# Tensor-product message passing on a graph with layer-normalised node features

A Trainium2 kernel in raw Bass, and a series of changes to it. Each change is traced through the code, then its result is given.

The kernel first passes over 98 blocks of 512 nodes: vector normalises, scalar applies the relu, tensor transposes and multiplies by the node weights, vector adds the result to x, and sync stores the rows, with each engine running its stages at fixed lags. During that pass pool splits the edge attributes into three bfloat16 parts, which tensor transposes and sync stores to DRAM. A second pass over 98 edge blocks gathers destination features, forms products with the replicated edge attributes, contracts them in PSUM banks 4 and 5, turns them into messages, merges repeated sources, and scatters with accumulation into `out`. Most working buffers have two slots chosen by block parity, and the node pass uses rings of 14 slots. Ordering between engines comes from explicit semaphores, and so does most ordering between dependent instructions of one engine; accumulating matmuls follow one another in queue order.

## The inputs

The reference program's inputs, by name, type and shape:

~~~text
x: float32 [50000, 160]
src: int32 [50000]
dst: int32 [50000]
edge_attr_32: float32 [50000, 32]
node_vec1: float32 [50000, 1]
L0_gnn_W1: float32 [64, 8, 64]
L0_gnn_W2: float32 [32, 8, 64]
L0_gnn_W3: float32 [64, 8, 32]
L0_gnn_W4: float32 [32, 8, 32]
L0_gnn_Wm: float32 [160, 160]
L0_gnn_bm: float32 [160]
L0_gnn_Wu: float32 [320, 160]
L0_gnn_bu: float32 [160]
~~~

## The kernel

This version passes the check below.

~~~python
import concourse.bass as bass
from concourse import mybir
from contextlib import ExitStack
F32 = mybir.dt.float32
BF16 = mybir.dt.bfloat16
I32 = mybir.dt.int32
ALU = mybir.AluOpType
ACT = mybir.ActivationFunctionType
N = 50000
S0, V0 = 64, 32
D = S0 + 3 * V0
EB = 8
DE = EB + 3 * EB
EPS = 1e-5
P = 128
G = 4
T = -(-N // (P * G)) * G
NB = T // G
NPAD = P * T
TAIL = N - (P - 1) * T
SPLIT = 112
RING = 14
RING2 = RING // 2
NB2 = NB // 2
FULL2 = TAIL // (2 * G)
assert NB % RING == 0 and TAIL % (2 * G) == 0
SRC_ROW = 3 * DE
KE = 112
STEPS = 6
EV0, EV1, OWNERS, EV2, ES0, ES1 = range(STEPS)
EV = (EV0, EV1, EV2)
REPS = {ES0: (0,), ES1: (1,), OWNERS: (8,), EV0: (2, 3), EV1: (4, 5), EV2: (6, 7)}
CHUNKS = {ES0: 5, ES1: 5, OWNERS: 0, EV0: 4, EV1: 4, EV2: 4}
FIRST = [sum(CHUNKS[v] for v in range(u)) for u in range(STEPS)]
PRODUCTS = sum(CHUNKS.values())
XS, XV, Y3 = 0, 2, 5
OPERANDS = 7
BY_DMA = ((XS, 0), (XS + 1, V0), (XV, S0))
AUX_STEP = {1: 0, 3: 1, 4: 2, 5: 3}
AUX = 4
CONTRACT = {OWNERS: EV0, EV2: EV1, ES0: EV2, ES1: ES0}
MD_STEP = {1: (2, 3), 3: (1, 0), 4: (1, 1), 5: (1, 2)}
W = G * P
DUMP = N
assert TAIL % G == 0 and NPAD >= N + P and S0 == 2 * V0 and P == 4 * V0
class At:
    def __init__(self, i, u):
        self.g = i * RING + u
        self.slot = u % RING
        self.slot2 = self.slot // 2
        self.par = u % 2
        self.turn = i + u // RING
def after(k, n):
    return not isinstance(k, int) or k >= n
def pass_over_nodes(engine, *stages):
    for u in range(RING):
        for stage, lag in stages:
            if u >= lag:
                stage(At(0, u - lag))
    with engine.Fori(1, NB // RING) as i:
        for u in range(RING):
            for stage, lag in stages:
                stage(At(i, u - lag))
    for u in range(max(lag for _, lag in stages)):
        for stage, lag in stages:
            if u < lag:
                stage(At(NB // RING - 1, RING + u - lag))
def tp_message_passing(nc, x, src, dst, e, w1, w2, w3, w4, wm, bm, wu, bu, out):
    ctx = ExitStack()
    with ctx:
        def sb(name, shape, dt):
            return ctx.enter_context(nc.sbuf_tensor(name, shape, dt))
        def sem(name):
            return ctx.enter_context(nc.semaphore(name))
        h_dram = nc.dram_tensor("h_dram", (NPAD, D), F32, kind="Internal").ap()
        et_dram = nc.dram_tensor("et_dram", (NB * KE, W), BF16, kind="Internal").ap()
        ident = sb("ident", [P, P], F32)
        ident_b = sb("ident_b", [P, P], BF16)
        upto = sb("upto", [P, P], F32)
        pick = sb("pick", [KE, DE], BF16)
        rep = sb("rep", [KE, 9, P], BF16)
        sum_b = sb("sum_b", [P, V0], F32)
        dump_row = sb("dump_row", [P, 1], F32)
        w1c = sb("w1c", [P, 2, 2, S0], F32)
        w2c = sb("w2c", [P, 2, S0], F32)
        w4c = sb("w4c", [P, 2, V0], F32)
        w3c = sb("w3c", [P, 2, P], F32)
        wma = sb("wma", [P, D], F32)
        wmb = sb("wmb", [P, D], F32)
        wmta = sb("wmta", [P, 2, P], F32)
        wmtb = sb("wmtb", [P, 2, P], F32)
        wub = sb("wub", [P, 2, D], F32)
        wfa = sb("wfa", [P, D], F32)
        wfb = sb("wfb", [P, D], F32)
        wta = sb("wta", [P, D], F32)
        wtb = sb("wtb", [P, D], F32)
        perm_a = sb("perm_a", [P, D], F32)
        perm_b = sb("perm_b", [V0, D], F32)
        src_i = sb("src_i", [P, NB, G], I32)
        dst_i = sb("dst_i", [P, NB, G], I32)
        part_i = sb("part_i", [P, 2, NB, G], I32)
        src_f = sb("src_f", [P, NB, 2, G], F32)
        src_b = sb("src_b", [P, NB, 2, G], BF16)
        prod = sb("prod", [P, 2, PRODUCTS, W], F32)
        prod_flat = prod[:, :, :, :].rearrange("p a b c -> p (a b c)")
        ring_cols = RING * G * D
        x_s, h_s = (prod_flat[:, n * ring_cols:(n + 1) * ring_cols].rearrange("p (r g d) -> p r g d", r=RING, g=G)
                    for n in range(2))
        z_s = prod_flat[:, 2 * ring_cols:2 * ring_cols + 2 * G * D].rearrange("p (q g d) -> p q g d", q=2, g=G)
        e_at = 2 * ring_cols + 2 * G * D
        e_s = prod_flat[:, e_at:e_at + RING * G * DE].rearrange("p (r g d) -> p r g d", r=RING, g=G)
        ep_s = sb("ep_s", [P, 2, G, KE], BF16)
        er_s = sb("er_s", [P, 2, G, DE], F32)
        et_w = sb("et_w", [KE, RING, W], BF16)
        stats = sb("stats", [P, 2, G, 6], F32)
        mv = sb("mv", [P, 2, G, 2], F32)
        std = sb("std", [P, 2, G], F32)
        rstd = sb("rstd", [P, 2, G], F32)
        eps = sb("eps", [P, 1], F32)
        hta = sb("hta", [P, 2, W], F32)
        htb = sb("htb", [P, 2, W], F32)
        et = sb("et", [KE, 2, W], BF16)
        hg = sb("hg", [P, 2, G, D], F32)
        operand = sb("operand", [P, 2, OPERANDS, W], F32)
        ht_raw = sb("ht_raw", [P, W], F32)
        tpa = sb("tpa", [P, W], F32)
        tpb = sb("tpb", [P, W], F32)
        same = sb("same", [P, 2, G, P], F32)
        count = sb("count", [P, G], F32)
        shift = sb("shift", [P, G], F32)
        row_f = sb("row_f", [P, 2, G], F32)
        m_s = sb("m_s", [P, G, D], F32)
        dd_s = sb("dd_s", [P, 2, G, D], F32)
        dst_slot = sb("dst_slot", [P, 2, G], I32)
        srcf_slot = sb("srcf_slot", [P, 2, 2, G], F32)
        row_slot = sb("row_slot", [P, 2, G], I32)
        ps = ctx.enter_context(nc.psum_tensor("ps", [P, 8, W], F32))
        def pair_of(u):
            n = 2 * (u % 2)
            return ps[:, n:n + 2, :]
        n_et = ps[0:KE, 7, 0:W // 2].bitcast(BF16)
        s_wuload = sem("node_weights_loaded")
        s_wload = sem("weights_loaded")
        s_iload = sem("indices_loaded")
        s_const = sem("pool_constants")
        s_zero = sem("weights_zeroed")
        s_pad = sem("indices_padded")
        s_prep = sem("vector_prep")
        s_wt = sem("node_weights_ready")
        s_scaled = sem("tensor_product_weights_ready")
        s_wt_ps = sem("weights_transposed")
        s_wt_sb = sem("weights_copied")
        s_tables = sem("tables_ready")
        s_passed = sem("pool_waits_passed")
        s_passed_v = sem("vector_waits_passed")
        s_x = [sem(f"x_loaded{q}") for q in range(RING2)]
        s_e = [sem(f"e_loaded{q}") for q in range(RING2)]
        s_stat = sem("node_stats")
        s_var = sem("node_variance")
        s_std = sem("node_deviation")
        s_rstd = sem("node_inverse_deviation")
        s_z = sem("node_normalised")
        s_h = sem("node_relu")
        s_ht_ps = sem("node_transposed")
        s_ht = sem("node_transposed_copied")
        s_base_ps = sem("node_product")
        s_base = sem("node_base")
        s_split = sem("edge_split_chain")
        s_ep = sem("edge_split")
        s_et_ps = sem("edge_transposed")
        s_et = sem("edge_transposed_copied")
        s_hst = [sem(f"h_stored{q}") for q in range(RING2)]
        s_bst = [sem(f"base_stored{q}") for q in range(RING2)]
        s_est = [sem(f"et_stored{q}") for q in range(RING2)]
        s_etl = [sem(f"et_loaded{q}") for q in range(2)]
        s_dslot = sem("dst_slot_ready")
        s_mslot = sem("src_slots_ready")
        s_gath = [sem(f"h_gathered{q}") for q in range(2)]
        s_rep = sem("edge_replicated")
        s_prod = sem("products_ready")
        s_vsum = sem("vector_products_added")
        s_contr = sem("products_contracted")
        s_oper = [sem(f"operands_replicated{q}") for q in range(2)]
        s_aux = sem("aux_in_psum")
        s_auxc = sem("aux_copied")
        s_tp = sem("tensor_product_copied")
        s_md = sem("messages_in_psum")
        s_mdc = sem("messages_copied")
        s_shift = sem("vector_row_shift")
        s_same = sem("same_source_ready")
        s_rows = sem("row_numbers_ready")
        s_scat = sem("scattered")
        def by_partition(ap):
            return ap.rearrange("(p t) c -> p (t c)", t=T)
        def full_columns(ap, width):
            return bass.AP(tensor=ap.tensor, offset=0, ap=[[T * width, P], [1, TAIL * width]])
        def pair(view, width, j):
            return view[:, bass.ds(j * (2 * G * width), 2 * G * width)]
        def slots(buf, q):
            return buf[:, 2 * q:2 * q + 2].rearrange("p a g c -> p (a g c)")
        n_wload = [0]
        def ld(engine, dst_ap, src_ap):
            engine.dma_start(dst_ap, src_ap).then_inc(s_wload, 16)
            n_wload[0] += 16
        def rows_in_order(dst_a, dst_b, mat):
            vec = mat[S0:D, :].rearrange("(c i) n -> c i n", i=3)
            return ((dst_a[0:S0, :], mat[0:S0, :]), (dst_a[S0:S0 + V0, :], vec[:, 0, :]),
                    (dst_a[S0 + V0:P, :], vec[:, 1, :]), (dst_b[0:V0, :], vec[:, 2, :]))
        block = ctx.enter_context(nc.Block())
        @block.sync
        def _(sp):
            inputs = ((x_s, x, D, s_x), (e_s, e, DE, s_e))
            def load(j, q, full, turn=0):
                if after(turn, 1):
                    sp.wait_ge(s_bst[q], turn * 16)
                for buf, ap, width, s in inputs:
                    if full:
                        sp.dma_start(slots(buf, q), pair(full_columns(ap, width), width, j)).then_inc(s[q], 16)
                        sp.sem_inc(s[q], 16)
                    else:
                        head = by_partition(ap[0:(P - 1) * T, :])
                        for p0, p1 in ((0, SPLIT), (SPLIT, P - 1)):
                            sp.dma_start(slots(buf, q)[p0:p1], pair(head[p0:p1], width, j)).then_inc(s[q], 16)
            def store(j, q):
                sp.wait_ge(s_h, j * 2 + 2)
                sp.dma_start(pair(by_partition(h_dram), D, j), slots(h_s, q)).then_inc(s_hst[q], 16)
                sp.wait_ge(s_et, j * 2 + 2)
                sp.dma_start(et_dram.rearrange("(b k) w -> k b w", k=KE)[:, bass.ds(j * 2, 2), :],
                             et_w[:, 2 * q:2 * q + 2, :]).then_inc(s_est[q], 16)
                sp.wait_ge(s_base, j * 2 + 2)
                sp.dma_start(pair(by_partition(out), D, j), slots(x_s, q)).then_inc(s_bst[q], 16)
            def load_product_weights():
                for r in range(4):
                    rows_r = slice(V0 * r, V0 * (r + 1))
                    for j in range(2):
                        ld(sp, w1c[rows_r, j, :, :], w1[:, 4 * j + r, :].rearrange("(h a) c -> a h c", h=2))
                    ld(sp, w2c[rows_r, :, :], w2.rearrange("a (j r) c -> r a j c", r=4)[r])
                    ld(sp, w4c[rows_r, :, :], w4.rearrange("a (j r) c -> r a j c", r=4)[r])
            def load_message_weights():
                ld(sp, w3c[0:S0, :, :], w3.rearrange("a (j b) c -> a j (b c)", j=2))
                for to, rows in rows_in_order(wma, wmb, wm):
                    ld(sp, to, rows)
                ld(sp, wmb[V0:V0 + 1, :], bm.rearrange("(o n) -> o n", o=1))
                ld(sp, wmb[S0:P, :], wm[0:S0, :])
                ld(sp, wub[:, 0, :], wu[D:D + P, :])
                ld(sp, wub[0:D - P, 1, :], wu[D + P:2 * D, :])
            AHEAD = 4
            load(0, 0, True)
            for table, flat in ((src_i, src), (dst_i, dst)):
                if table is src_i:
                    sp.wait_ge(s_pad, 1)
                v = table[:, :, :].rearrange("p b g -> p (b g)")
                head = flat[0:(P - 1) * T].rearrange("(p t) -> p t", t=T)
                sp.dma_start(v[0:SPLIT, :], head[0:SPLIT, :]).then_inc(s_iload, 16)
                sp.dma_start(v[SPLIT:P - 1, :], head[SPLIT:P - 1, :]).then_inc(s_iload, 16)
                sp.dma_start(v[P - 1:P, 0:TAIL], flat[(P - 1) * T:N].rearrange("(p t) -> p t", p=1)).then_inc(s_iload, 16)
            for j in range(1, AHEAD):
                load(j, j, True)
            for j in range(RING2):
                load(j + AHEAD, (j + AHEAD) % RING2, True, (j + AHEAD) // RING2)
                store(j, j)
                if j == 1:
                    load_product_weights()
                if j == 4:
                    sp.wait_ge(s_zero, 2)
                    load_message_weights()
            with sp.Fori(1, 3) as i:
                for q in range(RING2):
                    load(i * RING2 + (q + AHEAD), (q + AHEAD) % RING2, True, i + (q + AHEAD) // RING2)
                    store(i * RING2 + q, q)
            for j in range(3 * RING2, 4 * RING2):
                load(j + AHEAD, (j + AHEAD) % RING2, j + AHEAD < FULL2, (j + AHEAD) // RING2)
                store(j, j % RING2)
            with sp.Fori(4, 6) as i:
                for q in range(RING2):
                    load(i * RING2 + (q + AHEAD), (q + AHEAD) % RING2, False, i + (q + AHEAD) // RING2)
                    store(i * RING2 + q, q)
            for j in range(6 * RING2, NB2):
                if j + AHEAD < NB2:
                    load(j + AHEAD, (j + AHEAD) % RING2, False, (j + AHEAD) // RING2)
                store(j, j % RING2)
            for q in range(RING2):
                sp.wait_ge(s_est[q], 16 * (NB // RING))
            def load_et(k, q):
                sp.dma_start(et[:, q, :], et_dram[bass.ds(k * KE, KE), :]).then_inc(s_etl[q], 16)
            def replicate_operands(k, q):
                sp.wait_ge(s_auxc, k * AUX + 1)
                for slot, row in BY_DMA:
                    for r in range(4):
                        sp.dma_start(operand[V0 * r:V0 * (r + 1), q, slot, :],
                                     ht_raw[row:row + V0, :]).then_inc(s_oper[q], 16)
            load_et(0, 0)
            load_et(1, 1)
            replicate_operands(0, 0)
            replicate_operands(1, 1)
            with sp.Fori(1, NB // 2) as i:
                for q in range(2):
                    k = i * 2 + q
                    sp.wait_ge(s_rep, (k - 2) * STEPS + STEPS)
                    load_et(k, q)
                    replicate_operands(k, q)
        @block.gpsimd
        def _(pool):
            pool.memset(ident[:, :], 0.0).then_inc(s_const, 1)
            pool.memset(ident_b[:, :], 0.0).then_inc(s_const, 1)
            pool.memset(pick[:, :], 0.0).then_inc(s_const, 1)
            pool.memset(sum_b[:, :], 0.0).then_inc(s_const, 1)
            pool.memset(upto[:, :], 1.0).then_inc(s_const, 1)
            pool.iota(dump_row[:, :], [[0, 1]], base=DUMP, channel_multiplier=1,
                      allow_small_or_imprecise_dtypes=True).then_inc(s_const, 1)
            pool.wait_ge(s_const, 6)
            for m in (ident, ident_b):
                pool.affine_select(out=m[:, :], in_=m[:, :], compare_op=ALU.not_equal, fill=1.0, base=0,
                                   pattern=[[-1, P]], channel_multiplier=1).then_inc(s_const, 1)
            pool.affine_select(out=upto[:, :], in_=upto[:, :], compare_op=ALU.is_ge, fill=0.0, base=0,
                               pattern=[[-1, P]], channel_multiplier=1).then_inc(s_const, 1)
            for n in range(3):
                pool.affine_select(out=pick[:, :], in_=pick[:, :], compare_op=ALU.not_equal, fill=1.0, base=-DE * n,
                                   pattern=[[-1, DE]], channel_multiplier=1).then_inc(s_const, 1)
                pool.wait_ge(s_const, 10 + n)
            for n in range(4):
                pool.affine_select(out=sum_b[:, :], in_=sum_b[:, :], compare_op=ALU.not_equal, fill=1.0, base=-V0 * n,
                                   pattern=[[-1, V0]], channel_multiplier=1).then_inc(s_const, 1)
                pool.wait_ge(s_const, 13 + n)
            def wait(s, value):
                pool.wait_ge(s, value)
                pool.sem_inc(s_passed, 1)
            def split(b):
                def link(ins, n):
                    ins.then_inc(s_split, 1)
                    wait(s_split, b.g * 4 + n)
                wait(s_e[b.slot2], (b.turn + 1) * 32)
                if after(b.g, 2):
                    wait(s_et_ps, b.g - 1)
                part = ep_s[:, b.par, :, 0:3 * DE].rearrange("p g (n d) -> p g n d", n=3)
                rest, e_in = er_s[:, b.par], e_s[:, b.slot]
                pool.tensor_copy(ep_s[:, b.par, :, SRC_ROW:SRC_ROW + 2],
                                 src_b[:, bass.ds(b.g, 1)].rearrange("p b n g -> p (b g) n"))
                link(pool.tensor_copy(part[:, :, 0, :], e_in), 1)
                link(pool.tensor_tensor(rest, e_in, part[:, :, 0, :], ALU.subtract), 2)
                link(pool.tensor_copy(part[:, :, 1, :], rest), 3)
                link(pool.tensor_tensor(rest, rest, part[:, :, 1, :], ALU.subtract), 4)
                pool.tensor_copy(part[:, :, 2, :], rest).then_inc(s_ep, 1)
            pool.wait_ge(s_tables, 1)
            pass_over_nodes(pool, (split, 0))
            def gather(k, q, t):
                pool.indirect_dma_start(
                    out=hg[:, q, t, :], out_offset=None, in_=h_dram,
                    in_offset=bass.IndirectOffsetOnAxis(ap=dst_slot[:, q, t:t + 1], axis=0),
                ).then_inc(s_gath[q], 16)
            def scatter(k, q, t):
                if t in (0, 2):
                    wait(s_mdc, k * 4 + 3 + t // 2)
                if after(k, 1) or t > 0:
                    wait(s_scat, k * (G * 16) + t * 16)
                pool.indirect_dma_start(
                    out=out, out_offset=bass.IndirectOffsetOnAxis(ap=row_slot[:, q, t:t + 1], axis=0),
                    in_=dd_s[:, q, t, :], in_offset=None, compute_op=ALU.add,
                ).then_inc(s_scat, 16)
            def add_products(k, q, i3):
                wait(s_prod, k * STEPS + EV[i3] + 1)
                f = FIRST[EV[i3]] + 2
                pool.tensor_tensor(prod[:, q, f, :], prod[:, q, f, :], prod[:, q, f + 1, :], ALU.add).then_inc(s_vsum, 1)
            for q in range(RING2):
                pool.wait_ge(s_hst[q], 16 * (NB // RING))
            for k in range(2):
                wait(s_dslot, k + 1)
                for t in range(G):
                    gather(k, k, t)
            for q in range(RING2):
                pool.wait_ge(s_bst[q], 16 * (NB // RING))
            def edge_block(k, q, with_gather=True, with_products=True):
                if with_gather:
                    wait(s_aux, k * AUX + 2)
                    wait(s_dslot, k + 3)
                if after(k, 2):
                    wait(s_rows, k - 1)
                for t in range(G):
                    if with_gather:
                        gather(k + 2, q, t)
                    if with_products and t >= 1:
                        add_products(k, q, t - 1)
                    if after(k, 2):
                        scatter(k - 2, q, t)
            for k in range(4):
                edge_block(k, k % 2)
            with pool.Fori(2, NB // 2 - 1) as i:
                for q in range(2):
                    edge_block(i * 2 + q, q)
            for k in range(NB - 2, NB + 2):
                edge_block(k, k % 2, with_gather=False, with_products=k < NB)
            pool.wait_ge(s_scat, NB * G * 16)
        @block.scalar
        def _(act):
            act.wait_ge(s_zero, 1)
            for to, rows in rows_in_order(wta, wtb, wu[0:D, :]):
                act.dma_start(to, rows).then_inc(s_wuload, 16)
            act.dma_start(wtb[V0:V0 + 1, :], bu.rearrange("(o n) -> o n", o=1)).then_inc(s_wuload, 16)
            def deviation(b):
                act.wait_ge(s_var, b.g + 1)
                if after(b.g, 2):
                    act.wait_ge(s_rstd, b.g - 1)
                nc.scalar.activation(std[:, b.par, :], mv[:, b.par, :, 1], ACT.Sqrt, bias=eps[:, 0:1],
                                     scale=1.0).then_inc(s_std, 1)
            def relu(b):
                act.wait_ge(s_z, b.g + 1)
                if after(b.g, RING):
                    act.wait_ge(s_hst[b.slot2], b.turn * 16)
                nc.scalar.activation(h_s[:, b.slot, :, 0:S0], z_s[:, b.par, :, 0:S0], ACT.Relu)
                nc.scalar.activation(h_s[:, b.slot, :, S0:D].rearrange("p g (i c) -> p g i c", i=3),
                                     z_s[:, b.par, :, S0:D].rearrange("p g (c i) -> p g i c", i=3),
                                     ACT.Relu).then_inc(s_h, 1)
            def copy_transposed(b):
                act.wait_ge(s_ht_ps, b.g + 1)
                if after(b.g, 2):
                    act.wait_ge(s_base_ps, b.g - 1)
                nc.scalar.activation(hta[:, b.par, :], ps[:, b.par, :], ACT.Copy)
                nc.scalar.activation(htb[0:V0, b.par, :], ps[0:V0, 2, :], ACT.Copy).then_inc(s_ht, 1)
                act.wait_ge(s_et_ps, b.g + 1)
                if after(b.g, RING):
                    act.wait_ge(s_est[b.slot2], b.turn * 16)
                nc.scalar.activation(et_w[:, b.slot, :], n_et, ACT.Copy).then_inc(s_et, 1)
            pass_over_nodes(act, (deviation, 0), (copy_transposed, 2), (relu, 1))
            act.wait_ge(s_wt_ps, 1)
            nc.scalar.activation(wmta[:, :, :], ps[:, 0, 0:2 * P].rearrange("p (a b) -> p a b", a=2), ACT.Copy)
            nc.scalar.activation(wmtb[0:V0, :, :], ps[0:V0, 1, 0:2 * P].rearrange("p (a b) -> p a b", a=2),
                                 ACT.Copy).then_inc(s_wt_sb, 1)
            act.wait_ge(s_wt_ps, 2)
            nc.scalar.activation(wfa[:, :], ps[:, 2, 0:D], ACT.Copy)
            nc.scalar.activation(wfb[:, :], ps[:, 3, 0:D], ACT.Copy).then_inc(s_wt_sb, 1)
            act.wait_ge(s_tables, 1)
            act.wait_ge(s_iload, 96)
            def slot_dst(k, q):
                nc.scalar.activation(dst_slot[:, q, :], dst_i[:, bass.ds(k, 1), :].rearrange("p b g -> p (b g)"),
                                     ACT.Copy).then_inc(s_dslot, 1)
            def slot_src(k, q):
                nc.scalar.activation(srcf_slot[:, q].rearrange("p a g -> p (a g)"),
                                     src_f[:, bass.ds(k, 1)].rearrange("p b a g -> p (b a g)"),
                                     ACT.Copy).then_inc(s_mslot, 1)
            def copy_aux(k, q, n, turn):
                act.wait_ge(s_aux, k * AUX + n + 1)
                if n == 0:
                    if after(k, 1):
                        act.wait_ge(s_oper[1 - q], (turn + 1) * (4 * len(BY_DMA) * 16))
                    if after(k, 2):
                        act.wait_ge(s_prod, (k - 1) * STEPS)
                    nc.scalar.activation(ht_raw[:, :], ps[:, 6, :], ACT.Copy).then_inc(s_auxc, 1)
                elif n == 1:
                    for r in range(4):
                        last = nc.scalar.activation(operand[V0 * r:V0 * (r + 1), q, XV + 2, :], ps[0:V0, 6, :], ACT.Copy)
                    last.then_inc(s_auxc, 1)
                else:
                    nc.scalar.activation(operand[:, q, Y3 + n - 2, :], ps[:, 6, :], ACT.Copy).then_inc(s_auxc, 1)
            def copy_v1(k, q):
                act.wait_ge(s_auxc, k * AUX + 1)
                for r in range(4):
                    nc.scalar.activation(operand[V0 * r:V0 * (r + 1), q, XV + 1, :], ht_raw[S0 + V0:P, :], ACT.Copy)
            def copy_md(k, q, n):
                act.wait_ge(s_md, k * 4 + n + 1)
                if n == 2 and after(k, 2):
                    act.wait_ge(s_scat, (k - 1) * (G * 16))
                j = n % 2
                dest = m_s[:, 2 * j:2 * j + 2, :] if n < 2 else dd_s[:, q, 2 * j:2 * j + 2, :]
                nc.scalar.activation(dest, ps[:, 7, 0:2 * D].rearrange("p (a b) -> p a b", a=2), ACT.Copy).then_inc(s_mdc, 1)
            def copy_tp(k):
                act.wait_ge(s_contr, k + 1)
                if after(k, 1):
                    act.wait_ge(s_md, (k - 1) * 4 + 2)
                nc.scalar.activation(tpa[:, :], ps[:, 4, :], ACT.Copy)
                nc.scalar.activation(tpb[0:V0, :], ps[0:V0, 5, :], ACT.Copy)
                nc.scalar.activation(tpb[S0:P, :], ps[S0:P, 5, :], ACT.Copy).then_inc(s_tp, 1)
            def edge_block(k, q, c, nxt=True, nxt2=True):
                o = 1 - q
                prev = after(k, 1)
                if prev:
                    copy_tp(k - 1)
                if nxt:
                    if prev:
                        act.wait_ge(s_same, k)
                    slot_src(k + 1, o)
                if nxt2:
                    act.wait_ge(s_aux, k * AUX + 2)
                    slot_dst(k + 2, q)
                for u in range(STEPS):
                    if u in MD_STEP:
                        ago, n = MD_STEP[u]
                        if after(k, ago):
                            copy_md(k - ago, o if ago == 1 else q, n)
                    if nxt and u in AUX_STEP:
                        copy_aux(k + 1, o, AUX_STEP[u], c)
                    if nxt and u == 2:
                        copy_v1(k + 1, o)
            slot_dst(0, 0)
            slot_dst(1, 1)
            slot_src(0, 0)
            copy_aux(0, 0, 0, None)
            copy_v1(0, 0)
            for n in range(1, AUX):
                copy_aux(0, 0, n, None)
            edge_block(0, 0, 0)
            edge_block(1, 1, 0)
            with act.Fori(1, NB // 2 - 1) as i:
                for q in range(2):
                    edge_block(i * 2 + q, q, i)
            edge_block(NB - 2, 0, NB // 2 - 1, nxt2=False)
            edge_block(NB - 1, 1, NB // 2 - 1, nxt=False, nxt2=False)
            copy_tp(NB - 1)
            copy_md(NB - 2, 0, 3)
            for n in range(4):
                copy_md(NB - 1, 1, n)
        @block.vector
        def _(dve):
            v = nc.vector
            v.memset(wtb[:, :], 0.0).then_inc(s_zero, 1)
            for m in (w3c[:, :, :], wmb[:, :], wub[:, :, :], wmtb[:, :, :]):
                last = v.memset(m, 0.0)
            last.then_inc(s_zero, 1)
            for m, value in ((htb[:, :, :], 0.0), (tpb[:, :], 0.0), (perm_a[:, :], 0.0), (perm_b[:, :], 0.0),
                             (eps[:, :], EPS), (dst_i[:, :, :], 0), (ep_s[:, :, :, :], 0.0),
                             (rep[:, 8, :], 0.0)):
                last = v.memset(m, value)
            last.then_inc(s_prep, 1)
            dve.wait_ge(s_const, 6)
            v.tensor_scalar(src_i[:, :, :].rearrange("p b g -> p (b g)"),
                            dump_row[:, 0:1].to_broadcast([P, T]), 0.0, None, ALU.add).then_inc(s_pad, 1)
            dve.wait_ge(s_prep, 1)
            v.memset(tpb[V0:V0 + 1, :], 1.0)
            v.memset(htb[V0:V0 + 1, :, :], 1.0)
            dve.wait_ge(s_const, 9)
            v.tensor_copy(perm_a[0:S0, 0:S0], ident[0:S0, 0:S0])
            for m, r0, i3 in ((perm_a, S0, 0), (perm_a, S0 + V0, 1), (perm_b, 0, 2)):
                last = v.tensor_copy(m[r0:r0 + V0, S0:D].rearrange("r (c i) -> r i c", i=3)[:, i3, :],
                                     ident[r0:r0 + V0, r0:r0 + V0])
            last.then_inc(s_prep, 1)
            dve.wait_ge(s_prep, 2)
            dve.wait_ge(s_iload, 96)
            v.tensor_copy(src_f[:, :, 0, :], src_i[:, :, :])
            v.tensor_scalar(part_i[:, 0], src_i[:, :, :], 8, 8, ALU.logical_shift_right, ALU.logical_shift_left)
            v.tensor_scalar(part_i[:, 1], src_i[:, :, :], 255, None, ALU.bitwise_and).then_inc(s_prep, 1)
            dve.wait_ge(s_prep, 3)
            v.tensor_scalar(src_f[:, :, 1, :], src_f[:, :, 0, :], -1.0, dump_row[:, 0:1], ALU.mult, ALU.add)
            v.tensor_copy(src_b[:, :, 0, :], part_i[:, 0])
            v.tensor_copy(src_b[:, :, 1, :], part_i[:, 1]).then_inc(s_tables, 1)
            dve.wait_ge(s_wuload, 80)
            v.tensor_tensor(wta[:, :], wta[:, :], perm_a[:, :], ALU.add)
            v.tensor_tensor(wtb[0:V0, :], wtb[0:V0, :], perm_b[:, :], ALU.add).then_inc(s_wt, 1)
            dve.wait_ge(s_const, 12)
            for r in range(8):
                if r < 2:
                    cols = pick[:, 4 * r:4 * r + 4]
                else:
                    i3, j = (r - 2) // 2, (r - 2) % 2
                    cols = pick[:, EB:DE].rearrange("k (b i) -> k i b", i=3)[:, i3, 4 * j:4 * j + 4]
                v.tensor_copy(rep[:, r, :].rearrange("k (b a) -> k b a", a=V0),
                              cols[:, :, None].to_broadcast([KE, 4, V0]))
            v.memset(rep[SRC_ROW:SRC_ROW + 2, 8, :], 1.0)
            def statistics(b):
                dve.wait_ge(s_x[b.slot2], (b.turn + 1) * 32)
                for t in range(G):
                    last = v.bn_stats(out=stats[:, b.par, t, :], in_=x_s[:, b.slot, t, :])
                last.then_inc(s_stat, 1)
                dve.wait_ge(s_stat, b.g + 1)
                dve.sem_inc(s_passed_v, 1)
                for t in range(G):
                    last = v.bn_aggr(out=mv[:, b.par, t, :], in_=stats[:, b.par, t, :])
                last.then_inc(s_var, 1)
            def normalise(b):
                dve.wait_ge(s_std, b.g + 1)
                v.reciprocal(rstd[:, b.par, :], std[:, b.par, :]).then_inc(s_rstd, 1)
                dve.wait_ge(s_rstd, b.g + 1)
                if after(b.g, 2):
                    dve.wait_ge(s_h, b.g - 1)
                for t in range(G):
                    last = v.tensor_scalar(z_s[:, b.par, t, :], x_s[:, b.slot, t, :], mv[:, b.par, t, 0:1],
                                           rstd[:, b.par, t:t + 1], ALU.subtract, ALU.mult)
                last.then_inc(s_z, 1)
            def add_base(b):
                dve.wait_ge(s_base_ps, b.g + 1)
                for j in range(2):
                    last = v.tensor_tensor(x_s[:, b.slot, 2 * j:2 * j + 2, :],
                                           ps[:, 3 + 2 * b.par + j, 0:2 * D].rearrange("p (a b) -> p a b", a=2),
                                           x_s[:, b.slot, 2 * j:2 * j + 2, :], ALU.add)
                last.then_inc(s_base, 1)
            pass_over_nodes(dve, (statistics, 0), (normalise, 1), (add_base, 4))
            dve.wait_ge(s_wload, n_wload[0])
            half = 0.5 ** 0.5
            for m, scale in ((w1c[:, :, :, :], (S0 * EB) ** -0.5 * half), (w2c[:, :, :], (3.0 * V0 * EB) ** -0.5 * half),
                             (w4c[:, :, :], (V0 * EB) ** -0.5 * half), (w3c[:, :, :], (S0 * EB) ** -0.5 * half)):
                last = v.tensor_scalar(m, m, scale, None, ALU.mult)
            last.then_inc(s_scaled, 1)
            def products(k, q, c, u):
                dve.wait_ge(s_rep, k * STEPS + u + 1)
                if u == 0:
                    dve.wait_ge(s_auxc, (k + 1) * AUX)
                    dve.wait_ge(s_oper[q], (c + 1) * (4 * len(BY_DMA) * 16))
                    if after(k, 2):
                        dve.wait_ge(s_contr, k - 1)
                banks = pair_of(u)
                op = operand[:, q]
                f = FIRST[u]
                if u in (ES0, ES1):
                    last = v.tensor_tensor(prod[:, q, f:f + 5, :], op[:, XS:XS + 5, :],
                                           banks[:, 0:1, :].to_broadcast([P, 5, W]), ALU.mult)
                else:
                    i3 = EV.index(u)
                    v.tensor_tensor(prod[:, q, f:f + 2, :], op[:, XV + i3:XV + i3 + 1, :].to_broadcast([P, 2, W]),
                                    banks, ALU.mult)
                    last = v.tensor_tensor(prod[:, q, f + 2:f + 4, :], op[:, Y3:Y3 + 2, :], banks, ALU.mult)
                last.then_inc(s_prod, 1)
            def owners(k, q):
                dve.wait_ge(s_rep, k * STEPS + OWNERS + 1)
                dve.wait_ge(s_mslot, k + 1)
                if after(k, 2):
                    dve.wait_ge(s_md, (k - 2) * 4 + 4)
                for t in range(G):
                    last = v.scalar_tensor_tensor(out=same[:, q, t, :], in0=pair_of(OWNERS)[:, 0, P * t:P * (t + 1)],
                                                  scalar=srcf_slot[:, q, 0, t:t + 1], in1=upto[:, :],
                                                  op0=ALU.is_equal, op1=ALU.mult, accum_out=count[:, t:t + 1])
                last.then_inc(s_prod, 1)
                dve.wait_ge(s_prod, k * STEPS + OWNERS + 1)
                v.scalar_tensor_tensor(out=shift[:, :], in0=count[:, :], scalar=1.5, in1=srcf_slot[:, q, 1, :],
                                       op0=ALU.is_gt, op1=ALU.mult).then_inc(s_shift, 1)
                dve.wait_ge(s_shift, k + 1)
                v.tensor_tensor(row_f[:, q, :], shift[:, :], srcf_slot[:, q, 0, :], ALU.add).then_inc(s_same, 1)
            def row_numbers(k, q):
                dve.wait_ge(s_same, k + 1)
                if after(k, 2):
                    dve.wait_ge(s_scat, (k - 1) * (G * 16))
                v.tensor_copy(row_slot[:, q, :], row_f[:, q, :]).then_inc(s_rows, 1)
            def edge_block(k, q, c):
                for u in range(STEPS):
                    if u == OWNERS:
                        owners(k, q)
                    else:
                        products(k, q, c, u)
                    if u == EV2 and after(k, 1):
                        row_numbers(k - 1, 1 - q)
            for k in range(2):
                edge_block(k, k, 0)
            with dve.Fori(1, NB // 2) as i:
                for q in range(2):
                    edge_block(i * 2 + q, q, i)
            row_numbers(NB - 1, 1)
        @block.tensor
        def _(pe):
            mm = nc.tensor.matmul
            pe.wait_ge(s_const, 16)
            pe.wait_ge(s_wt, 1)
            def transposes(b):
                pe.wait_ge(s_h, b.g + 1)
                if after(b.g, 1):
                    pe.wait_ge(s_ht, b.g)
                for t in range(G):
                    nc.tensor.transpose(ps[:, b.par, P * t:P * (t + 1)], h_s[:, b.slot, t, 0:P], ident[:, :])
                for t in range(G):
                    last = nc.tensor.transpose(ps[0:V0, 2, P * t:P * (t + 1)], h_s[:, b.slot, t, P:D], ident[:, :])
                last.then_inc(s_ht_ps, 1)
                pe.wait_ge(s_ep, b.g + 1)
                if after(b.g, 1):
                    pe.wait_ge(s_et, b.g)
                for t in range(G):
                    last = nc.tensor.transpose(n_et[:, P * t:P * (t + 1)],
                                               ep_s[:, b.par, t, :], ident_b[:, :])
                last.then_inc(s_et_ps, 1)
            def product(b):
                pe.wait_ge(s_ht, b.g + 1)
                if after(b.g, 2):
                    pe.wait_ge(s_base, b.g - 1)
                for t in range(G):
                    o = ps[:, 3 + 2 * b.par + t // 2, D * (t % 2):D * (t % 2 + 1)]
                    mm(o, hta[:, b.par, P * t:P * (t + 1)], wta[:, :], start=True, stop=False)
                    last = mm(o, htb[:, b.par, P * t:P * (t + 1)], wtb[:, :], start=False, stop=True)
                last.then_inc(s_base_ps, 1)
            pass_over_nodes(pe, (product, 2), (transposes, 0))
            pe.wait_ge(s_base, NB)
            pe.wait_ge(s_et, NB)
            pe.wait_ge(s_wload, n_wload[0])
            for n, m in enumerate((wma, wmb)):
                nc.tensor.transpose(ps[:, 0, P * n:P * (n + 1)], m[:, 0:P], ident[:, :])
                last = nc.tensor.transpose(ps[0:D - P, 1, P * n:P * (n + 1)], m[:, P:D], ident[:, :])
            last.then_inc(s_wt_ps, 1)
            pe.wait_ge(s_wt_sb, 1)
            for n in range(2):
                mm(ps[:, 2 + n, 0:D], wmta[:, n, :], wub[:, 0, :], start=True, stop=False)
                last = mm(ps[:, 2 + n, 0:D], wmtb[:, n, :], wub[:, 1, :], start=False, stop=True)
            last.then_inc(s_wt_ps, 1)
            pe.wait_ge(s_wt_sb, 2)
            pe.wait_ge(s_scaled, 1)
            def aux(k, q, c, n):
                if after(k, 1) or n > 0:
                    pe.wait_ge(s_auxc, k * AUX + n)
                if n == 0:
                    pe.wait_ge(s_gath[q], (c + 1) * (G * 16))
                    for t in range(G):
                        r = nc.tensor.transpose(ps[:, 6, P * t:P * (t + 1)], hg[:, q, t, 0:P], ident[:, :])
                elif n == 1:
                    for t in range(G):
                        r = nc.tensor.transpose(ps[0:V0, 6, P * t:P * (t + 1)], hg[:, q, t, P:D], ident[:, :])
                else:
                    r = mm(ps[:, 6, :], w3c[:, n - 2, :], ht_raw[:, :], start=True, stop=True)
                r.then_inc(s_aux, 1)
            def replicate(k, q, c, u):
                if u == 0:
                    pe.wait_ge(s_etl[q], (c + 1) * 16)
                if after(k, 1) or u >= 2:
                    pe.wait_ge(s_prod, k * STEPS + u - 1)
                banks = pair_of(u)
                for j, r in enumerate(REPS[u]):
                    last = mm(banks[:, j, :], rep[:, r, :], et[:, q, :], start=True, stop=True)
                last.then_inc(s_rep, 1)
            tp_s = [ps[0:S0, 4, :], ps[S0:P, 5, :]]
            tp_v = [ps[S0:S0 + V0, 4, :], ps[S0 + V0:P, 4, :], ps[0:V0, 5, :]]
            def contract(k, q, u):
                pe.wait_ge(s_prod, k * STEPS + u + 1)
                if u == EV0 and after(k, 1):
                    pe.wait_ge(s_tp, k)
                pr = prod[:, q]
                f = FIRST[u]
                if u in EV:
                    for h in range(2):
                        mm(tp_s[h], w2c[:, h, :], pr[:, f + h, :], start=(u == EV0), stop=False)
                else:
                    n = (ES0, ES1).index(u)
                    for h in range(2):
                        mm(tp_s[h], w1c[:, n, h, :], pr[:, f + h, :], start=False, stop=(u == ES1))
                    for i3 in range(3):
                        mm(tp_v[i3], w4c[:, n, :], pr[:, f + 2 + i3, :], start=(u == ES0), stop=False)
            def contract_added(k, q):
                pe.wait_ge(s_vsum, k * 3 + 3)
                for i3 in range(3):
                    last = mm(tp_v[i3], sum_b[:, :], prod[:, q, FIRST[EV[i3]] + 2, :], start=False, stop=True)
                last.then_inc(s_contr, 1)
            def messages(k, q, n):
                if n == 0:
                    pe.wait_ge(s_tp, k + 1)
                if n > 0 or after(k, 1):
                    pe.wait_ge(s_mdc, k * 4 + n)
                for t in (2 * (n % 2), 2 * (n % 2) + 1):
                    o = ps[:, 7, D * (t % 2):D * (t % 2 + 1)]
                    if n < 2:
                        mm(o, tpa[:, P * t:P * (t + 1)], wfa[:, :], start=True, stop=False)
                        last = mm(o, tpb[:, P * t:P * (t + 1)], wfb[:, :], start=False, stop=True)
                    else:
                        last = mm(o, same[:, q, t, :], m_s[:, t, :], start=True, stop=True)
                last.then_inc(s_md, 1)
            def edge_block(k, q, c, nxt=True):
                o = 1 - q
                for u in range(STEPS):
                    replicate(k, q, c, u)
                    if u == 0 and after(k, 1):
                        contract(k - 1, o, ES1)
                    if u == 1 and after(k, 1):
                        contract_added(k - 1, o)
                    if u in CONTRACT:
                        contract(k, q, CONTRACT[u])
                    if u in MD_STEP:
                        ago, n = MD_STEP[u]
                        if after(k, ago):
                            messages(k - ago, o if ago == 1 else q, n)
                    if nxt and u in AUX_STEP:
                        aux(k + 1, o, c + q, AUX_STEP[u])
            for n in range(AUX):
                aux(0, 0, 0, n)
            edge_block(0, 0, 0)
            edge_block(1, 1, 0)
            with pe.Fori(1, NB // 2 - 1) as i:
                for q in range(2):
                    edge_block(i * 2 + q, q, i)
            edge_block(NB - 2, 0, NB // 2 - 1)
            edge_block(NB - 1, 1, NB // 2 - 1, nxt=False)
            contract(NB - 1, 1, ES1)
            contract_added(NB - 1, 1)
            messages(NB - 2, 0, 3)
            for n in range(4):
                messages(NB - 1, 1, n)
_INS = ["x", "src", "dst", "edge_attr_32", "L0_gnn_W1", "L0_gnn_W2", "L0_gnn_W3", "L0_gnn_W4", "L0_gnn_Wm",
        "L0_gnn_bm", "L0_gnn_Wu", "L0_gnn_bu"]
def kernel(**inputs):
    import numpy as np
    import concourse.bacc as bacc
    from concourse.bass_utils import run_bass_kernel_spmd
    nc = bacc.Bacc("TRN2", target_bir_lowering=False, num_devices=1)
    arrays, args = {}, []
    for name in _INS:
        a = np.ascontiguousarray(inputs[name])
        arrays[f"in_{name}"] = a
        args.append(nc.dram_tensor(f"in_{name}", a.shape, mybir.dt.from_np(a.dtype), kind="ExternalInput").ap())
    out = nc.dram_tensor("out_rows", (NPAD, D), F32, kind="ExternalOutput").ap()
    tp_message_passing(nc, *args, out)
    r = run_bass_kernel_spmd(nc, [arrays], core_ids=[0])
    return r.results[0]["out_rows"][0:N]
~~~

## The check

Each version is built for the chip and then run in the instruction-level simulator with its race detector on. The run must end, and the outputs must be finite and agree with the reference within bounds. A version can fail by a data race (a PSUM bank conflict among them), a semaphore race, a deadlock, NaN or inf, wrong values, a read of memory that it has not written, or a refusal by the build. The simulator fills memory that was never written with NaN and refuses most reads of bytes that still belong to an earlier tile.

## Change 1, to the kernel above

~~~diff
--- before.py
+++ after.py
@@ -467,8 +467,7 @@
                 if after(k, 1):
                     act.wait_ge(s_md, (k - 1) * 4 + 2)
                 nc.scalar.activation(tpa[:, :], ps[:, 4, :], ACT.Copy)
-                nc.scalar.activation(tpb[0:V0, :], ps[0:V0, 5, :], ACT.Copy)
-                nc.scalar.activation(tpb[S0:P, :], ps[S0:P, 5, :], ACT.Copy).then_inc(s_tp, 1)
+                nc.scalar.activation(tpb[:, :], ps[:, 5, :], ACT.Copy).then_inc(s_tp, 1)
             def edge_block(k, q, c, nxt=True, nxt2=True):
                 o = 1 - q
                 prev = after(k, 1)
@@ -515,7 +514,7 @@
             for m in (w3c[:, :, :], wmb[:, :], wub[:, :, :], wmtb[:, :, :]):
                 last = v.memset(m, 0.0)
             last.then_inc(s_zero, 1)
-            for m, value in ((htb[:, :, :], 0.0), (tpb[:, :], 0.0), (perm_a[:, :], 0.0), (perm_b[:, :], 0.0),
+            for m, value in ((htb[:, :, :], 0.0), (perm_a[:, :], 0.0), (perm_b[:, :], 0.0),
                              (eps[:, :], EPS), (dst_i[:, :, :], 0), (ep_s[:, :, :, :], 0.0),
                              (rep[:, 8, :], 0.0)):
                 last = v.memset(m, value)
@@ -524,7 +523,6 @@
             v.tensor_scalar(src_i[:, :, :].rearrange("p b g -> p (b g)"),
                             dump_row[:, 0:1].to_broadcast([P, T]), 0.0, None, ALU.add).then_inc(s_pad, 1)
             dve.wait_ge(s_prep, 1)
-            v.memset(tpb[V0:V0 + 1, :], 1.0)
             v.memset(htb[V0:V0 + 1, :, :], 1.0)
             dve.wait_ge(s_const, 9)
             v.tensor_copy(perm_a[0:S0, 0:S0], ident[0:S0, 0:S0])
@@ -559,14 +557,16 @@
                 for t in range(G):
                     last = v.bn_stats(out=stats[:, b.par, t, :], in_=x_s[:, b.slot, t, :])
                 last.then_inc(s_stat, 1)
+            def aggregate(b):
                 dve.wait_ge(s_stat, b.g + 1)
                 dve.sem_inc(s_passed_v, 1)
                 for t in range(G):
                     last = v.bn_aggr(out=mv[:, b.par, t, :], in_=stats[:, b.par, t, :])
                 last.then_inc(s_var, 1)
-            def normalise(b):
+            def invert(b):
                 dve.wait_ge(s_std, b.g + 1)
                 v.reciprocal(rstd[:, b.par, :], std[:, b.par, :]).then_inc(s_rstd, 1)
+            def normalise(b):
                 dve.wait_ge(s_rstd, b.g + 1)
                 if after(b.g, 2):
                     dve.wait_ge(s_h, b.g - 1)
@@ -581,7 +581,10 @@
                                            ps[:, 3 + 2 * b.par + j, 0:2 * D].rearrange("p (a b) -> p a b", a=2),
                                            x_s[:, b.slot, 2 * j:2 * j + 2, :], ALU.add)
                 last.then_inc(s_base, 1)
-            pass_over_nodes(dve, (statistics, 0), (normalise, 1), (add_base, 4))
+            pass_over_nodes(dve, (statistics, 0), (invert, 1), (aggregate, 0), (normalise, 1), (add_base, 4))
+            v.memset(ps[V0:S0, 5, :], 0.0).then_inc(s_prep, 1)
+            dve.wait_ge(s_prep, 4)
+            v.memset(ps[V0:V0 + 1, 5, :], 1.0)
             dve.wait_ge(s_wload, n_wload[0])
             half = 0.5 ** 0.5
             for m, scale in ((w1c[:, :, :, :], (S0 * EB) ** -0.5 * half), (w2c[:, :, :], (3.0 * V0 * EB) ** -0.5 * half),
~~~

The change copies all of ps bank 5 into tpb, moving the constant rows from tpb into that bank by memset after the node pass, and splits the statistics and normalise stages. Two things are to be checked: whether add_base's last reads of ps bank 5 are ordered before the memset of rows V0:S0, and whether those rows hold their constants at every copy_tp.

`add_base` runs at lag 4, so its last call is block 97 with `b.par` 1. Its two additions read `ps[:, 3 + 2 * b.par + j, 0:2 * D]`: bank 5 for j = 0, bank 6 for j = 1. The call waits for `s_base_ps` at 98, raised by `product(97)`, which itself waited for `s_base` at 96. That chain covers vector's additions of blocks 0 to 95 and no later one.

The next vector instruction is `v.memset(ps[V0:S0, 5, :], 0.0)`, with no wait before it. It overwrites rows 32 to 63, columns 0 to 319 included, which block 97's first addition reads. The Trainium skill (VectorE: DVE Perf Modes) calls the drain between vector operations a start-to-start gap and not a visibility fence, and for the race detector queue position alone, without a semaphore wait, does not order the two. The write races with the read of bank 5.

For the constants, `s_prep` stands at 3 after setup and the first memset makes it 4, so `dve.wait_ge(s_prep, 4)` orders the 1.0. Later matmuls into bank 5 write only `ps[0:V0, 5, :]` and `ps[S0:P, 5, :]`. That place holds; the unguarded memset fails.

Verdict: it fails with a data race.

Result: the version failed with a data race.

~~~text
RaceCondition: Single-core race (core 0)
WRITE(ps) without proper synchronization with prior op READ(ps) which is DVE instruction #1504, but this WRITE is only synchronized with DVE instructions through #1501.
Prior Instruction I-3681 : DVE TensorTensor wait:S[node_product]>=98 out=[dt.float32@prod_set+8320:[[22528, 128], [1, 320]]] in=[dt.float32@ps_set+2560:[[4096, 128], [1, 320]], dt.float32@prod_set+8320:[[22528, 128], [1, 320]]] op=AluOpType.add 
Current Instruction I-3683 : DVE Memset out=[dt.float32@ps_set+133632:[[4096, 32], [1, 512]]] mode=Const constant=0  update:S[vector_prep]++1
~~~

## Change 2, to the kernel above

~~~diff
--- before.py
+++ after.py
@@ -467,8 +467,7 @@
                 if after(k, 1):
                     act.wait_ge(s_md, (k - 1) * 4 + 2)
                 nc.scalar.activation(tpa[:, :], ps[:, 4, :], ACT.Copy)
-                nc.scalar.activation(tpb[0:V0, :], ps[0:V0, 5, :], ACT.Copy)
-                nc.scalar.activation(tpb[S0:P, :], ps[S0:P, 5, :], ACT.Copy).then_inc(s_tp, 1)
+                nc.scalar.activation(tpb[:, :], ps[:, 5, :], ACT.Copy).then_inc(s_tp, 1)
             def edge_block(k, q, c, nxt=True, nxt2=True):
                 o = 1 - q
                 prev = after(k, 1)
@@ -515,7 +514,7 @@
             for m in (w3c[:, :, :], wmb[:, :], wub[:, :, :], wmtb[:, :, :]):
                 last = v.memset(m, 0.0)
             last.then_inc(s_zero, 1)
-            for m, value in ((htb[:, :, :], 0.0), (tpb[:, :], 0.0), (perm_a[:, :], 0.0), (perm_b[:, :], 0.0),
+            for m, value in ((htb[:, :, :], 0.0), (perm_a[:, :], 0.0), (perm_b[:, :], 0.0),
                              (eps[:, :], EPS), (dst_i[:, :, :], 0), (ep_s[:, :, :, :], 0.0),
                              (rep[:, 8, :], 0.0)):
                 last = v.memset(m, value)
@@ -524,7 +523,6 @@
             v.tensor_scalar(src_i[:, :, :].rearrange("p b g -> p (b g)"),
                             dump_row[:, 0:1].to_broadcast([P, T]), 0.0, None, ALU.add).then_inc(s_pad, 1)
             dve.wait_ge(s_prep, 1)
-            v.memset(tpb[V0:V0 + 1, :], 1.0)
             v.memset(htb[V0:V0 + 1, :, :], 1.0)
             dve.wait_ge(s_const, 9)
             v.tensor_copy(perm_a[0:S0, 0:S0], ident[0:S0, 0:S0])
@@ -559,14 +557,16 @@
                 for t in range(G):
                     last = v.bn_stats(out=stats[:, b.par, t, :], in_=x_s[:, b.slot, t, :])
                 last.then_inc(s_stat, 1)
+            def aggregate(b):
                 dve.wait_ge(s_stat, b.g + 1)
                 dve.sem_inc(s_passed_v, 1)
                 for t in range(G):
                     last = v.bn_aggr(out=mv[:, b.par, t, :], in_=stats[:, b.par, t, :])
                 last.then_inc(s_var, 1)
-            def normalise(b):
+            def invert(b):
                 dve.wait_ge(s_std, b.g + 1)
                 v.reciprocal(rstd[:, b.par, :], std[:, b.par, :]).then_inc(s_rstd, 1)
+            def normalise(b):
                 dve.wait_ge(s_rstd, b.g + 1)
                 if after(b.g, 2):
                     dve.wait_ge(s_h, b.g - 1)
@@ -581,7 +581,11 @@
                                            ps[:, 3 + 2 * b.par + j, 0:2 * D].rearrange("p (a b) -> p a b", a=2),
                                            x_s[:, b.slot, 2 * j:2 * j + 2, :], ALU.add)
                 last.then_inc(s_base, 1)
-            pass_over_nodes(dve, (statistics, 0), (normalise, 1), (add_base, 4))
+            pass_over_nodes(dve, (statistics, 0), (invert, 1), (aggregate, 0), (normalise, 1), (add_base, 4))
+            dve.wait_ge(s_base, NB)
+            v.memset(ps[V0:S0, 5, :], 0.0).then_inc(s_prep, 1)
+            dve.wait_ge(s_prep, 4)
+            v.memset(ps[V0:V0 + 1, 5, :], 1.0)
             dve.wait_ge(s_wload, n_wload[0])
             half = 0.5 ** 0.5
             for m, scale in ((w1c[:, :, :, :], (S0 * EB) ** -0.5 * half), (w2c[:, :, :], (3.0 * V0 * EB) ** -0.5 * half),
~~~

The change fills tpb by one copy of ps bank 5, whose constant rows vector sets after waiting for s_base to reach NB, and splits the node statistics and normalise stages. Two things are to be checked: whether both memsets of bank 5 are ordered between add_base's last reads and the first copy_tp, and whether no later matmul disturbs rows V0:S0.

`add_base` raises `s_base` once per block, on its j = 1 addition, so 98 is reached with block 97, whose j = 0 addition reads bank 5. The Trainium skill (PSUM — Partial Sum Buffer) gives VectorE a strict FIFO queue, so `dve.wait_ge(s_base, NB)` covers that read. Setup leaves `s_prep` at 3; the zero memset makes it 4, and the 1.0 follows that wait. Behind both on vector is the scaling that raises `s_scaled`. Tensor waits for `s_scaled` before `aux` and `contract`, and `copy_tp` waits for `s_contr`. Both memsets precede the first copy.

Later writes to bank 5 are `tp_v[2]`, rows 0 to 31, and `tp_s[1]`, rows 64 to 127. By the same page a starting matmul clears written bits, not data, in the quadrants it writes. Rows 32 to 63 keep 1.0 and zeros, and each copy fills all 128 rows of `tpb` before raising `s_tp`.

In the split stages `invert(b - 1)` needs `deviation(b - 1)`, fed by `aggregate(b - 1)` one turn earlier, so no circle forms.

Verdict: it passes the check.

Result: the version passed the check.

## Change 3, to the kernel above

This one passes the check and is taken as given; a later change starts from it.

~~~diff
--- before.py
+++ after.py
@@ -36,10 +36,10 @@
 XS, XV, Y3 = 0, 2, 5
 OPERANDS = 7
 BY_DMA = ((XS, 0), (XS + 1, V0), (XV, S0))
-AUX_STEP = {1: 0, 3: 1, 4: 2, 5: 3}
+AUX_STEP = {0: 0, 3: 1, 4: 2, 5: 3}
 AUX = 4
 CONTRACT = {OWNERS: EV0, EV2: EV1, ES0: EV2, ES1: ES0}
-MD_STEP = {1: (2, 3), 3: (1, 0), 4: (1, 1), 5: (1, 2)}
+MD_STEP = {1: (2, 3), 2: (1, 0), 3: (1, 1), 4: (1, 2)}
 W = G * P
 DUMP = N
 assert TAIL % G == 0 and NPAD >= N + P and S0 == 2 * V0 and P == 4 * V0
@@ -633,7 +633,7 @@
                         owners(k, q)
                     else:
                         products(k, q, c, u)
-                    if u == EV2 and after(k, 1):
+                    if u == EV0 and after(k, 1):
                         row_numbers(k - 1, 1 - q)
             for k in range(2):
                 edge_block(k, k, 0)
@@ -671,7 +671,7 @@
                     mm(o, hta[:, b.par, P * t:P * (t + 1)], wta[:, :], start=True, stop=False)
                     last = mm(o, htb[:, b.par, P * t:P * (t + 1)], wtb[:, :], start=False, stop=True)
                 last.then_inc(s_base_ps, 1)
-            pass_over_nodes(pe, (product, 2), (transposes, 0))
+            pass_over_nodes(pe, (product, 1), (transposes, 0))
             pe.wait_ge(s_base, NB)
             pe.wait_ge(s_et, NB)
             pe.wait_ge(s_wload, n_wload[0])
@@ -725,11 +725,11 @@
                         mm(tp_s[h], w1c[:, n, h, :], pr[:, f + h, :], start=False, stop=(u == ES1))
                     for i3 in range(3):
                         mm(tp_v[i3], w4c[:, n, :], pr[:, f + 2 + i3, :], start=(u == ES0), stop=False)
-            def contract_added(k, q):
-                pe.wait_ge(s_vsum, k * 3 + 3)
-                for i3 in range(3):
-                    last = mm(tp_v[i3], sum_b[:, :], prod[:, q, FIRST[EV[i3]] + 2, :], start=False, stop=True)
-                last.then_inc(s_contr, 1)
+                if u == ES1:
+                    pe.wait_ge(s_vsum, k * 3 + 3)
+                    for i3 in range(3):
+                        last = mm(tp_v[i3], sum_b[:, :], pr[:, FIRST[EV[i3]] + 2, :], start=False, stop=True)
+                    last.then_inc(s_contr, 1)
             def messages(k, q, n):
                 if n == 0:
                     pe.wait_ge(s_tp, k + 1)
@@ -749,8 +749,6 @@
                     replicate(k, q, c, u)
                     if u == 0 and after(k, 1):
                         contract(k - 1, o, ES1)
-                    if u == 1 and after(k, 1):
-                        contract_added(k - 1, o)
                     if u in CONTRACT:
                         contract(k, q, CONTRACT[u])
                     if u in MD_STEP:
@@ -769,7 +767,6 @@
             edge_block(NB - 2, 0, NB // 2 - 1)
             edge_block(NB - 1, 1, NB // 2 - 1, nxt=False)
             contract(NB - 1, 1, ES1)
-            contract_added(NB - 1, 1)
             messages(NB - 2, 0, 3)
             for n in range(4):
                 messages(NB - 1, 1, n)
~~~

## Change 4, on top of change 2

~~~diff
--- before.py
+++ after.py
@@ -467,7 +467,8 @@
                 if after(k, 1):
                     act.wait_ge(s_md, (k - 1) * 4 + 2)
                 nc.scalar.activation(tpa[:, :], ps[:, 4, :], ACT.Copy)
-                nc.scalar.activation(tpb[:, :], ps[:, 5, :], ACT.Copy).then_inc(s_tp, 1)
+                nc.scalar.activation(tpb[0:V0, :], ps[0:V0, 5, :], ACT.Copy)
+                nc.scalar.activation(tpb[S0:P, :], ps[S0:P, 5, :], ACT.Copy).then_inc(s_tp, 1)
             def edge_block(k, q, c, nxt=True, nxt2=True):
                 o = 1 - q
                 prev = after(k, 1)
~~~

The change replaces copy_tp's single copy of ps bank 5 into tpb with two copies, of rows 0:V0 and S0:P. Two things are to be checked: whether every row of tpb that the messages matmul reads has been written, and whether row V0 of tpb holds the 1.0 that multiplies the bias row of wfb.

`copy_tp` now writes `tpb[0:V0, :]`, rows 0 to 31, and `tpb[S0:P, :]`, rows 64 to 127. In the version it starts from, vector's setup has neither the zero memset of `tpb` nor the memset of its row `V0`; the full copy of bank 5 was the only writer of rows 32 to 63. `messages` with n < 2 issues `last = mm(o, tpb[:, P * t:P * (t + 1)], wfb[:, :], start=False, stop=True)`, which contracts over all 128 partitions. The first such matmul is block 0's message step 0, issued in tensor's second `edge_block` once `s_tp` reaches 1. At that point 32 of the 128 rows of `tpb` have never been written, so the read takes unwritten memory.

The 1.0 is set by `v.memset(ps[V0:V0 + 1, 5, :], 1.0)` and stays in PSUM, because neither copy includes row 32. Row 32 of `wfb` comes from `bm`, held in row `V0` of `wmb`, so the bias has no factor of one. This second fault sits in the same matmul operand, and the unwritten rows stop that read.

Verdict: it reads memory that it has not written, or goes out of bounds.

Result: the version read memory that it had not written, or went out of bounds.

~~~text
RuntimeError: Attempt to read data for sbuf tensor tpb (id: 49) accessed memory that's partially uninitialized
~~~

## Change 5, on top of change 3

~~~diff
--- before.py
+++ after.py
@@ -633,7 +633,7 @@
                         owners(k, q)
                     else:
                         products(k, q, c, u)
-                    if u == EV0 and after(k, 1):
+                    if u == EV2 and after(k, 1):
                         row_numbers(k - 1, 1 - q)
             for k in range(2):
                 edge_block(k, k, 0)
@@ -671,7 +671,7 @@
                     mm(o, hta[:, b.par, P * t:P * (t + 1)], wta[:, :], start=True, stop=False)
                     last = mm(o, htb[:, b.par, P * t:P * (t + 1)], wtb[:, :], start=False, stop=True)
                 last.then_inc(s_base_ps, 1)
-            pass_over_nodes(pe, (product, 1), (transposes, 0))
+            pass_over_nodes(pe, (product, 2), (transposes, 0))
             pe.wait_ge(s_base, NB)
             pe.wait_ge(s_et, NB)
             pe.wait_ge(s_wload, n_wload[0])
~~~

The change moves row_numbers back from step EV0 to step EV2 and returns the tensor engine's product stage to lag 2. Two things are to be checked: whether row_numbers at EV2 raises s_rows and gets s_scat without a cycle through add_products and contract, and whether hta and htb keep each block's data until product at lag 2 has read it.

`row_numbers(k - 1, 1 - q)` runs after vector's `products` of block k at EV2. It waits for `s_same` at k, from the preceding block's `owners`, and for `s_scat` at 64(k - 2), the scatters through block k - 3. Pool issues those in its block k - 1, which waits for `s_rows` at k - 2, from `row_numbers(k - 3)` in vector's block k - 2. `products` at EV2 needs `replicate(k, q, c, 3)`, which stands behind `contract(k - 1, o, ES1)` and its `s_vsum` wait at 3k. Pool's block k - 1 supplies that count too. The new `s_rows` value, k, is first awaited in pool's block k + 1, so no cycle closes.

`hta` and `htb` have two slots by parity. `product(b)` is in tensor's turn b + 2 and waits for `s_ht` at b + 1. The next writer of its slot is `copy_transposed(b + 2)`, which waits for `s_base_ps` at b + 1, the increment of `product(b)`. That product precedes `transposes(b + 2)` on tensor and does not need it, so the data is kept and the wait is satisfied.

Verdict: it passes the check.

Result: the version passed the check.

## Change 6, to the kernel above

~~~diff
--- before.py
+++ after.py
@@ -39,7 +39,7 @@
 AUX_STEP = {1: 0, 3: 1, 4: 2, 5: 3}
 AUX = 4
 CONTRACT = {OWNERS: EV0, EV2: EV1, ES0: EV2, ES1: ES0}
-MD_STEP = {1: (2, 3), 3: (1, 0), 4: (1, 1), 5: (1, 2)}
+MD_STEP = {1: (2, 3), 2: (1, 0), 3: (1, 1), 4: (1, 2)}
 W = G * P
 DUMP = N
 assert TAIL % G == 0 and NPAD >= N + P and S0 == 2 * V0 and P == 4 * V0
@@ -493,9 +493,7 @@
             slot_dst(0, 0)
             slot_dst(1, 1)
             slot_src(0, 0)
-            copy_aux(0, 0, 0, None)
-            copy_v1(0, 0)
-            for n in range(1, AUX):
+            for n in range(AUX):
                 copy_aux(0, 0, n, None)
             edge_block(0, 0, 0)
             edge_block(1, 1, 0)
@@ -581,7 +579,7 @@
                                            ps[:, 3 + 2 * b.par + j, 0:2 * D].rearrange("p (a b) -> p a b", a=2),
                                            x_s[:, b.slot, 2 * j:2 * j + 2, :], ALU.add)
                 last.then_inc(s_base, 1)
-            pass_over_nodes(dve, (statistics, 0), (normalise, 1), (add_base, 4))
+            pass_over_nodes(dve, (statistics, 0), (normalise, 1), (add_base, 3))
             dve.wait_ge(s_wload, n_wload[0])
             half = 0.5 ** 0.5
             for m, scale in ((w1c[:, :, :, :], (S0 * EB) ** -0.5 * half), (w2c[:, :, :], (3.0 * V0 * EB) ** -0.5 * half),
@@ -602,7 +600,7 @@
                     last = v.tensor_tensor(prod[:, q, f:f + 5, :], op[:, XS:XS + 5, :],
                                            banks[:, 0:1, :].to_broadcast([P, 5, W]), ALU.mult)
                 else:
-                    i3 = EV.index(u)
+                    i3 = u - EV0
                     v.tensor_tensor(prod[:, q, f:f + 2, :], op[:, XV + i3:XV + i3 + 1, :].to_broadcast([P, 2, W]),
                                     banks, ALU.mult)
                     last = v.tensor_tensor(prod[:, q, f + 2:f + 4, :], op[:, Y3:Y3 + 2, :], banks, ALU.mult)
~~~

The change moves three message steps earlier, drops the startup call copy_v1(0, 0), runs add_base at lag 3, and computes i3 in products as u - EV0. Two things are to be checked: whether operand slot XV+1 is written for block 0 before products reads it, and whether u - EV0 equals the position of u in EV for each of EV0, EV1 and EV2.

Slot `XV + 1` of `operand` is 3, and only `copy_v1` writes it: `BY_DMA` fills slots 0, 1 and 2, and `copy_aux` fills slots 4, 5 and 6. With `copy_v1(0, 0)` dropped, scalar's block 0 calls `copy_v1(1, 1)`, which writes parity 1, and parity 0 is first written in scalar's block 1 for block 2. No memset covers `operand`. Vector's `products` for block 0 passes its wait for `s_auxc` at 4, since the four `copy_aux` calls remain. At u = `EV0` it reads slots 2, 5 and 6, all written. At u = `EV1` it reads `op[:, XV + i3:XV + i3 + 1, :]` with i3 = 1, slot 3 of parity 0, which has never been written. The version reads uninitialised memory there.

`EV0`, `EV1` and `EV2` are 0, 1 and 3, so `u - EV0` gives 0, 1 and 3 where the positions in `EV` are 0, 1 and 2. At `EV2` the index selects slot 5, a `Y3` operand, in place of slot 4: wrong values. That step is u = 3, so the read at u = 1 is met first.

Verdict: it reads memory that it has not written, or goes out of bounds.

Result: the version read memory that it had not written, or went out of bounds.

~~~text
RuntimeError: Attempt to read data for sbuf tensor operand (id: 46) accessed memory that's uninitialized
~~~
